# A change to a kernel

A Trainium2 kernel in raw Bass. Each change is traced through the code before it is run; then its result is given, and at the end why.

## The inputs

The reference program's inputs, by name, type and shape:

~~~text
x: float32 [32, 64, 128]
ctx_1024: float32 [32, 1601, 128]
mask_BxS2_bf1: bool [32, 1601]
L0_xattn_self_out_w: float32 [128, 128]
L0_xattn_self_out_b: float32 [128]
L0_xattn_cross_in_w: float32 [384, 128]
L0_xattn_cross_in_b: float32 [384]
L0_xattn_cross_out_w: float32 [128, 128]
L0_xattn_cross_out_b: float32 [128]
L0_xattn_ln1_g: float32 [128]
L0_xattn_ln1_b: float32 [128]
L0_xattn_ln2_g: float32 [128]
L0_xattn_ln2_b: float32 [128]
L0_xattn_ln3_g: float32 [128]
L0_xattn_ln3_b: float32 [128]
L0_xattn_ffn_w1: float32 [512, 128]
L0_xattn_ffn_b1: float32 [512]
L0_xattn_ffn_w2: float32 [128, 512]
L0_xattn_ffn_b2: float32 [128]
L0_attn_Wq: float32 [128, 128]
L0_attn_Wk: float32 [128, 128]
L0_attn_Wv: float32 [128, 128]
L0_attn_Wo: float32 [128, 128]
L0_attn_fmq_w: float32 [16, 16]
L0_attn_fmq_b: float32 [16]
L0_attn_fmk_w: float32 [16, 16]
L0_attn_fmk_b: float32 [16]
L0_attn_rms_w: float32 [16]
L0_ffn_Wr: float32 [128, 8]
L0_ffn_br: float32 [8]
L0_ffn_W1: float32 [8, 128, 192]
L0_ffn_b1: float32 [8, 192]
L0_ffn_W2: float32 [8, 192, 128]
L0_ffn_b2: float32 [8, 128]
L1_xattn_Wq: float32 [1024, 128]
L1_xattn_Wkv: float32 [2048, 128]
L1_xattn_Wout: float32 [128, 1024]
L1_xattn_b_out: float32 [128]
L1_attn_wq: float32 [128, 128]
L1_attn_bq: float32 [128]
L1_attn_wk: float32 [128, 128]
L1_attn_bk: float32 [128]
L1_attn_wv: float32 [128, 128]
L1_attn_bv: float32 [128]
L1_attn_wg: float32 [128, 128]
L1_attn_bg: float32 [128]
L1_attn_wo: float32 [128, 128]
L1_attn_bo: float32 [128]
L1_attn_wd: float32 [16, 128]
L1_attn_bd: float32 [16]
L1_attn_gamma: float32 [128]
L1_attn_beta: float32 [128]
L1_ffn_Wr: float32 [128, 8]
L1_ffn_br: float32 [8]
L1_ffn_W1: float32 [8, 128, 512]
L1_ffn_b1: float32 [8, 512]
L1_ffn_W2: float32 [8, 128, 512]
L1_ffn_b2: float32 [8, 512]
L1_ffn_W3: float32 [8, 512, 128]
L1_ffn_b3: float32 [8, 128]
~~~

## The kernel

This version passes the check below. Parts that the changes do not touch are left out, as marked.

~~~python
from contextlib import ExitStack
import numpy as np
import concourse.bass as bass
from concourse import mybir
P = 128
B, L, D = 32, 64, 128
S = 1601
PAIRS = B // 2
G = 4
GROUPS = PAIRS // G
H = 16
HD = D // H
# ... lines 13 to 15 left out
XD = 64
# ... lines 17 to 19 left out
E = 8
F0 = 512
# ... lines 22 to 24 left out
FT = F2 // P
# ... lines 26 to 38 left out
AX = mybir.AxisListType.X
STAGES = 9
def layout(items):
    at, n = {}, 0
    for name, w in items:
        at[name] = (n, w)
        n += w
    return at, n
W_ITEMS = [("self_out", D), ("c_wq", 4 * P), ("c_wk", P), ("c_wv", D), ("c_out", D), ("ffn1", F0), ("ffn2", F0),
# ... lines 48 to 57 stand in the diff
           ("low", 1), ("ones", 1), ("own", 2), ("shift", 2 * HD), ("diag", 4 * L), ("num_a", L), ("num_b", L),
           ("den_a", L), ("den_b", L),
           ("causal", L), ("rot", P), ("cos", L), ("sin", L), ("cosq", L), ("sinq", L), ("dist", L), ("head4", 4),
           ("off2", 2),
           ("twice", 2 * P), ("minus", P)]
C_AT, C_N = layout(C_ITEMS)
def constants():
    p = np.arange(P)
    t = {}
    t["ident"] = np.eye(P)
# ... lines 68 to 80 left out
    col = np.arange(4 * L)[None] // L
    t["diag"] = np.where(col < 3, (row[:, None] // HV == col) & (row[:, None] < 3 * HV), row[:, None] < HV)
# ... lines 83 to 113 left out
def build(nc, A, out, stages=STAGES):
    ctx = ExitStack()
    with ctx:
        c = Shared()
        c.nc, c.A, c.out = nc, A, out
        c.sem = lambda name: ctx.enter_context(nc.semaphore(name))
        sb = lambda name, shape, dt=F32: ctx.enter_context(nc.sbuf_tensor(name, shape, dt))
        c.ps = ctx.enter_context(nc.psum_tensor("banks", [P, 8, 512], F32))
        c.w = sb("weights", [P, W_N])
        c.r = sb("rows", [P, R_N])
# ... lines 124 to 126 left out
        c.xT = sb("xT", [P, PAIRS + 1, D])
# ... lines 128 to 134 left out
        c.eps = sb("eps", [P, 1])
        c.power = sb("minus_half", [P, 1])
        c.ARENA = 33000
        c.arena = sb("arena", [P, c.ARENA])
        def W(name, a=0, b=None):
            s, n = W_AT[name]
            return c.w[:, s + a:s + (n if b is None else b)]
        def R(name):
            s, n = R_AT[name]
            return c.r[:, s:s + n]
        def C(name, a=0, b=None):
            s, n = C_AT[name]
            return c.c[:, s + a:s + (n if b is None else b)]
        c.W, c.R, c.C = W, R, C
# ... lines 149 to 153 left out
        for n, segment in enumerate(segments):
# ... lines 155 to 160 left out
            c.sem = new_sem
# ... lines 162 to 166 left out
def run_segment(c, parts, last):
    nc = c.nc
    before = []
    for m in parts:
        m.before, before = before, m.after
    with nc.Block() as block:
        def run(kind, eng):
            for m in parts:
                fn = m.engines.get(kind)
# ... lines 176 to 203 left out
    def f32(self, *shape):
        n = int(np.prod(shape))
        v = self.c.arena[:, self.at:self.at + n]
        self.at += n
        assert self.at <= self.c.ARENA, self.at
        if len(shape) > 1:
            names = "abcdef"[:len(shape)]
            v = v.rearrange(f"p ({' '.join(names)}) -> p {' '.join(names)}", **dict(zip(names[1:], shape[1:])))
        return v
# ... lines 213 to 221 left out
def nth(g, j, per=G):
    return g * per + (j + 1)
# ... lines 224 to 227 left out
def setup(c):
    A = c.A
    m = Stage()
    constant = c.sem("constants_set")
    def sp(eng):
        eng.dma_start(c.w[:], A["weights"]).then_inc(c.loaded, 16)
        eng.dma_start(c.r[:], A["rows"]).then_inc(c.loaded, 16)
        eng.dma_start(c.c[:], A["consts"]).then_inc(c.loaded, 16)
        eng.dma_start(c.x[:], A["x"].rearrange("(i b) l d -> (b l) i d", b=2)).then_inc(c.loaded, 16)
    def pool(eng):
        eng.memset(c.xT[:, PAIRS, :], 0.0).then_inc(constant, 1)
        eng.memset(c.one[:], 1.0).then_inc(constant, 1)
        eng.memset(c.dec[:], -5.0 * LN2).then_inc(constant, 1)
        eng.memset(c.eps[:], EPS).then_inc(constant, 1)
        eng.memset(c.power[:], -0.5).then_inc(constant, 1)
    m.engines = dict(sp=sp, pool=pool)
    m.after = [(c.loaded, 64), (constant, 5)]
    return m
def settle(c, dve):
    n = c.spared % 64
    dve.memset(c.spare[:, n:n + 1], 0.0)
    c.spared += 1
def wait_if(eng, sem, value):
    if value > 0:
        eng.wait_ge(sem, value)
# ... lines 253 to 255 left out
        self.stats = k.f32(G, 6)
        self.mv = k.f32(G, 2)
        self.rstd = k.f32(G, 1)
        self.s_stats, self.s_mv, self.s_rstd = (c.sem(f"{name}_{n}") for n in ("stats", "mean_var", "rstd"))
        self.log = k.f32(G)
        self.s_log = c.sem(f"{name}_log")
        self.ready = c.sem(f"{name}_ready")
        if affine:
            self.s_n, self.s_g = c.sem(f"{name}_normed"), c.sem(f"{name}_scaled")
    def dve(self, eng, g, src, dst, wait=None):
# ... lines 266 to 286 left out
    def act(self, eng, g):
        eng.wait_ge(self.s_mv, g * G + G)
        eng.activation(self.log, self.mv[:, :, 1], ACT.Ln, bias=self.c.eps[:, 0:1]).then_inc(self.s_log, 1)
        eng.wait_ge(self.s_log, g + 1)
        eng.activation(self.rstd[:, :, 0], self.log, ACT.Exp, scale=-0.5).then_inc(self.s_rstd, 1)
# ... lines 292 to 294 left out
        self.stats, self.mv = k.f32(PAIRS, 6), k.f32(PAIRS, 2)
        self.var, self.rstd = k.f32(PAIRS), k.f32(PAIRS)
        self.s_stats, self.s_mv, self.s_var, self.s_rstd, self.ready = (
            c.sem(f"{name}_{n}") for n in ("stats", "mean_var", "var", "rstd", "normed"))
# ... lines 299 to 306 left out
    def pool(self, eng):
        for g in range(GROUPS):
            r = slice(g * G, g * G + G)
            eng.wait_ge(self.s_mv, g * G + G)
            eng.tensor_tensor(self.var[:, r], self.mv[:, r, 1], self.c.eps[:].to_broadcast([P, G]), ALU.add).then_inc(self.s_var, 1)
            eng.wait_ge(self.s_var, g + 1)
            eng.tensor_tensor(self.rstd[:, r], self.var[:, r], self.c.power[:].to_broadcast([P, G]),
                              ALU.pow).then_inc(self.s_rstd, 1)
# ... lines 315 to 319 left out
class Turn:
    def __init__(self, c, name):
        self.c = c
        self.ps, self.ready = c.sem(f"{name}_psum"), c.sem(f"{name}_ready")
    def pe(self, eng, g, src, bank, made):
        for j in range(G):
            eng.wait_ge(made, nth(g, j))
            eng.transpose(bank(j), src(j), self.c.C("ident")).then_inc(self.ps, 1)
    def act(self, eng, g, bank, dst, **kw):
        for j in range(G):
            eng.wait_ge(self.ps, nth(g, j))
            eng.activation(dst(j), bank(j), ACT.Identity if kw else ACT.Copy, **kw).then_inc(self.ready, 1)
# ... lines 332 to 404 left out
def self_attention(c):
    m = Stage()
    k = Carver(c)
    N = PAIRS
    scale = D ** -0.5
# ... lines 410 to 417 left out
    oT = k.f32(G * D)
    stats, mv, var, rstd = k.f32(G, 6), k.f32(G, 2), k.f32(G), k.f32(G)
# ... lines 420 to 423 left out
    grp = lambda buf, g: buf[:, g * G:(g + 1) * G, :].rearrange("p i d -> p (i d)")
    QUAD = (0, 2, 1, 3)
    LAST = N + 6
    def pe(eng):
        def scores(i, y):
            bank = 2 * (i % 2)
# ... lines 430 to 443 left out
        def turn(i):
            wait_if(eng, s["probs"], i)
            if i == 0:
                eng.wait_ge(s["xT"], GROUPS)
            eng.wait_ge(s["all_exps"], i + 1)
            eng.wait_ge(s["rest_exps"], i + 1)
            for n in range(HP):
                o = c.ps[:, 4 + n // 4, (n % 4) * P:(n % 4 + 1) * P]
                r = slice(n * P, (n + 1) * P)
                eng.matmul(o, all_e[:, i % 2, r], c.C("ident"), start=True, stop=False)
                mm = eng.matmul(o, rest_e[:, i % 2, r], c.C("minus"), start=False, stop=True)
            mm.then_inc(s["probs_psum"], 1)
# ... lines 456 to 487 left out
        for g in range(GROUPS):
            bank = 4 + g % 2
# ... lines 490 to 518 left out
    def act(eng):
        def spread_keys(g):
            eng.wait_ge(s["xT"], g + 1)
            for h in range(4):
                eng.activation(keys[:, g * G:(g + 1) * G, :, h, :].rearrange("p i b q -> p (i b) q"),
                               grp(c.xT, g).rearrange("p (x q) -> p x q", q=L), ACT.Copy,
                               scale=c.C("head4")[:, h:h + 1]).then_inc(s["keys"], 1)
# ... lines 526 to 534 left out
        def copy_scores(i):
            bank = 2 * (i % 2)
# ... lines 537 to 576 left out
    def pool(eng):
        eng.memset(vals.rearrange("p i b h e d -> p (i b h e d)"), 0.0).then_inc(s["preset"], 1)
        eng.wait_ge(s["preset"], 1)
        for h2 in range(2):
            r = slice(h2 * L, (h2 + 1) * L)
            eng.memset(vals[r, :, :, :, h2, HD:HV].rearrange("p i b h d -> p (i b h) d"), 1.0).then_inc(s["preset"], 1)
        eng.wait_ge(s["preset"], 3)
        norms.pool(eng)
        for g in range(GROUPS):
            eng.wait_ge(s["mean_var"], 4 * g + 4)
            wait_if(eng, s["normed"], 4 * g)
            eng.tensor_tensor(var, mv[:, :, 1], c.eps[:].to_broadcast([P, G]), ALU.add).then_inc(s["var"], 1)
            eng.wait_ge(s["var"], g + 1)
            eng.tensor_tensor(rstd, var, c.power[:].to_broadcast([P, G]), ALU.pow).then_inc(s["rstd"], 1)
    def dve(eng):
# ... lines 592 to 615 left out
        def measure(g):
            eng.wait_ge(s["proj"], g + 1)
            for j in range(G):
                eng.bn_stats(stats[:, j, :], c.ps[:, 7, j * D:(j + 1) * D]).then_inc(s["stats"], 1)
            for j in range(G):
                eng.wait_ge(s["stats"], nth(g, j))
                settle(c, eng)
                eng.bn_aggr(mv[:, j, :], stats[:, j, :]).then_inc(s["mean_var"], 1)
# ... lines 624 to 641 left out
    m.engines = dict(pe=pe, dve=dve, act=act, pool=pool)
    m.after = [(s["yT"], GROUPS)]
    return m
def cross_attention_0(c):
    m = Stage()
    scale = HD ** -0.5
# ... lines 648 to 662 left out
    sem = lambda n: c.sem(f"x0_{n}")
# ... lines 664 to 686 left out
    def sp(eng):
        def load_ctx(i, b):
            bb, made = i * 2 + b, i * 8 + 4 * b - 4
# ... lines 690 to 751 left out
    def pe(eng):
# ... lines 753 to 810 left out
        def scores(i, v, st):
# ... lines 812 to 816 left out
            bank = 2 + 2 * (at % 2)
# ... lines 818 to 895 left out
    def dve(eng):
        def queries(i, b):
            eng.wait_ge(q_ps, i * 2 + b + 1)
            wait_if(eng, q_spread, i * 4 + 2 * b)
            eng.tensor_tensor(qf, c.ps[:, 7, 0:4 * L].rearrange("p (s q) -> p s q", q=L), spread(c.W("c_bq"), L),
                              ALU.add).then_inc(q_made, 1)
# ... lines 902 to 912 left out
        def spread_max(i, v):
# ... lines 914 to 919 left out
            eng.tensor_tensor(mxs[:, :, 1], mx, mxs[:, :, 0], ALU.subtract).then_inc(mx_low, 1)
# ... lines 921 to 923 left out
            eng.tensor_tensor(o, c.C("shift").rearrange("p (h d) -> p h d", h=2).unsqueeze(1).to_broadcast([P, 4, 2, HD]),
                              mxs.unsqueeze(3).to_broadcast([P, 4, 2, HD]), ALU.mult).then_inc(l_made, 1)
# ... lines 926 to 929 left out
        def mask_mix(i, v):
            n = unit_no(i, v)
            eng.wait_ge(o_ps, n + 1)
            eng.tensor_tensor(om[:].rearrange("p h q -> p (h q)"), c.ps[:, 6, 0:4 * L], c.C("diag"),
                              ALU.mult).then_inc(o_masked, 1)
            eng.wait_ge(o_masked, n + 1)
            eng.tensor_reduce(s1, om[:, 0:3, :].rearrange("p h q -> p q h"), AX, ALU.add).then_inc(s1_made, 1)
        def final(i, v):
            n = unit_no(i, v)
            b, r = v // 2, slice(v % 2 * L, v % 2 * L + L)
# ... lines 940 to 942 left out
            eng.tensor_tensor(c.o[r, i, b * L:(b + 1) * L], c.ps[r, 7, 0:L], rd[r, :], ALU.mult).then_inc(f_out, 1)
        eng.tensor_copy(unit, c.C("ident")).then_inc(unit_made, 1)
        eng.memset(lt.rearrange("p s n -> p (s n)"), 0.0).then_inc(l_zero, 1)
        for b in range(2):
            eng.tensor_copy(k4[:, b].rearrange("p s n -> p (s n)"), c.C("ones").to_broadcast([P, 4 * (S + 1)]))\
# ... lines 948 to 979 left out
    def act(eng):
        def keys(i, b, n):
# ... lines 982 to 984 left out
            eng.activation(kf[:, a:z], c.ps[:, 7, 0:z - a], ACT.Identity, bias=c.W("c_bk")).then_inc(k_copied, 1)
# ... lines 986 to 993 left out
        def exps(i, v, st):
            at = 7 * v + st
            eng.wait_ge(st_ps, i * 28 + at + 1)
            bank = 2 + 2 * (at % 2)
            w, n = (P, 512) if st < STEPS - 1 else (KL, 256)
            eng.activation(pr[0:w, at % 4, :].rearrange("p (x n) -> p x n", x=2)[:, :, 0:n], c.ps[0:w, bank:bank + 2, 0:n],
                           ACT.Exp, scale=scale).then_inc(p_made, 1)
# ... lines 1001 to 1015 left out
                                values(*((i, 1) if v == 0 else (i + 1, 0)), n)
                        elif more:
                            keys(i + 1, v // 2, n)
        pairs(eng, body)
    m.engines = dict(sp=sp, pool=pool, pe=pe, dve=dve, act=act)
    m.after = [(f_out, PAIRS * UNITS)]
    return m
def rows(buf):
    return lambda j: buf[:, j, :]
# ... lines 1025 to 1086 stand in the diff
    m = Stage()
    k = Carver(c)
    N = PAIRS
    xn, on = c.y, c.o
    wq, wk = k.f32(D), k.f32(D)
    off = k.f32(2, 2)
    nbk = k.f32(1)
    norms = Norms(c, k, "la_pre")
# ... lines 1095 to 1098 left out
    sq, oT = k.f32(G * D), k.f32(GROUPS, G * D)
    ss, lg, rr = k.f32(N * LH), k.f32(N * LH), k.f32(N * LH)
    s = {n: c.sem(f"la_{n}") for n in (
        "fold_psum", "folded", "offsets", "turned", "xT", "q_psum", "k_psum", "v_psum", "q_made", "k_made", "v_made",
        "attn_psum", "attn", "mix", "heads", "squares", "sums", "logs", "rstd", "scaled", "weighted", "oT_psum", "oT",
        "out_psum", "x_ready")}
    grp = lambda buf, g: buf[:, g * G:(g + 1) * G, :].rearrange("p i d -> p (i d)")
    by_head = lambda a: a.rearrange("p (h d) -> p h d", d=LD)
    def pe(eng):
        eng.matmul(c.ps[:, 0, 0:D], c.W("l_wq"), c.W("l_fq"), start=True, stop=True)
        eng.matmul(c.ps[:, 0, D:2 * D], c.W("l_wk"), c.W("l_fk"), start=True, stop=True).then_inc(s["fold_psum"], 1)
        for g in range(GROUPS):
            for j in range(G):
                i = g * G + j
                eng.wait_ge(norms.ready, i + 1)
                mm = eng.transpose(c.ps[:, 4 + g, j * P:(j + 1) * P], xn[:, i, :], c.C("ident"))
            mm.then_inc(s["turned"], 1)
        def project(g):
            if g == 0:
                eng.wait_ge(s["folded"], 3)
                eng.wait_ge(s["xT"], GROUPS)
            wait_if(eng, s["q_made"], 4 * g)
            eng.matmul(c.ps[:, 5, :], wq, grp(c.xT, g), start=True, stop=True).then_inc(s["q_psum"], 1)
            wait_if(eng, s["k_made"], 2 * g)
            eng.matmul(c.ps[:, 6, :], wk, grp(c.xT, g), start=True, stop=True).then_inc(s["k_psum"], 1)
            wait_if(eng, s["v_made"], g)
            for j in range(G):
                mm = eng.matmul(c.ps[:, 7, j * D:(j + 1) * D], c.xT[:, g * G + j, :], c.W("l_wv"), start=True, stop=True)
            mm.then_inc(s["v_psum"], 1)
        def attend(g):
            eng.wait_ge(s["q_made"], 4 * g + 4)
            eng.wait_ge(s["k_made"], 2 * g + 2)
            for half in range(2):
                wait_if(eng, s["attn"], 4 * (g - 1) + 2 * half + 2)
                for j in range(G):
                    for f in range(2):
                        for b in range(2):
                            for r in (2 * half, 2 * half + 1):
                                h = slice(HR * r, HR * r + HR)
# ... lines 1138 to 1142 left out
        def mix(g):
# ... lines 1144 to 1146 left out
            for j in range(G):
                for h in range(LH):
                    for b in range(2):
                        r = slice(b * L, (b + 1) * L)
# ... lines 1151 to 1163 left out
        for g in range(GROUPS + 1):
            if g < GROUPS:
                eng.wait_ge(s["weighted"], g + 1)
                for j in range(G):
                    mm = eng.transpose(c.ps[:, g, j * P:(j + 1) * P], on[:, g * G + j, :], c.C("ident"))
                mm.then_inc(s["oT_psum"], 1)
            if g > 0:
                eng.wait_ge(s["oT"], g)
                for j in range(G):
                    mm = eng.matmul(c.ps[:, 3 + g, j * D:(j + 1) * D], oT[:, g - 1, j * P:(j + 1) * P], c.W("l_wo"),
                                    start=True, stop=True)
                mm.then_inc(s["out_psum"], 1)
    def act(eng):
# ... lines 1177 to 1179 left out
        eng.activation(nbk, c.W("l_bk"), ACT.Copy, scale=-1.0).then_inc(s["folded"], 1)
        for g in range(GROUPS):
            eng.wait_ge(s["turned"], g + 1)
            eng.activation(grp(c.xT, g), c.ps[:, 4 + g, :], ACT.Copy).then_inc(s["xT"], 1)
# ... lines 1184 to 1186 left out
        for g in range(GROUPS):
            eng.wait_ge(s["q_psum"], g + 1)
            for f in range(2):
                for h in range(2):
                    eng.activation(qs[:, g, f, :, h, :], cols(c.ps[:, 5, :]), ACT.Exp, scale=1.0 - 2.0 * f,
                                   bias=off[:, f, h:h + 1]).then_inc(s["q_made"], 1)
            eng.wait_ge(s["k_psum"], g + 1)
            for f, b in ((0, c.W("l_bk")), (1, nbk)):
                eng.activation(kf[:, g, f, :], c.ps[:, 6, :], ACT.Exp, scale=1.0 - 2.0 * f, bias=b).then_inc(s["k_made"], 1)
        eng.wait_ge(s["sums"], GROUPS)
        eng.activation(lg, ss, ACT.Ln, scale=1.0 / LD, bias=c.eps[:, 0:1]).then_inc(s["logs"], 1)
        eng.wait_ge(s["logs"], 1)
        eng.activation(rr, lg, ACT.Exp, scale=-0.5).then_inc(s["rstd"], 1)
        for g in range(GROUPS):
            eng.wait_ge(s["oT_psum"], g + 1)
            eng.activation(oT[:, g, :], c.ps[:, g, :], ACT.Copy).then_inc(s["oT"], 1)
    def pool(eng):
        norms.pool(eng)
    def dve(eng):
        one = lambda n: c.W(n).to_broadcast([P, 2])
        eng.tensor_tensor(off[:, 0, :], c.C("off2"), one("l_bq"), ALU.add).then_inc(s["offsets"], 1)
        eng.tensor_tensor(off[:, 1, :], c.C("off2"), one("l_bq"), ALU.subtract).then_inc(s["offsets"], 1)
# ... lines 1209 to 1211 left out
        def values(g):
            eng.wait_ge(s["v_psum"], g + 1)
            eng.tensor_copy(grp(v, g), c.ps[:, 7, :]).then_inc(s["v_made"], 1)
        def masked(g):
            for r in range(4):
                eng.wait_ge(s["attn_psum"], 2 * g + r // 2 + 1)
                wait_if(eng, s["mix"], g - 1)
                eng.tensor_tensor(at[:, g % 2, r, :].rearrange("p (x q) -> p x q", q=L),
                                  c.ps[:, r, :].rearrange("p (x q) -> p x q", q=L), spread(c.C("causal"), 2 * G, 1),
                                  ALU.mult).then_inc(s["attn"], 1)
        def squares(g):
            eng.wait_ge(s["mix"], g + 1)
            eng.tensor_copy(grp(on, g), c.ps[:, 4, :]).then_inc(s["heads"], 1)
            eng.wait_ge(s["heads"], g + 1)
            wait_if(eng, s["sums"], g)
            eng.tensor_tensor(sq, grp(on, g), grp(on, g), ALU.mult).then_inc(s["squares"], 1)
            eng.wait_ge(s["squares"], g + 1)
            eng.tensor_reduce(ss[:, g * G * LH:(g + 1) * G * LH], by_head(sq), AX, ALU.add).then_inc(s["sums"], 1)
# ... lines 1230 to 1235 left out
        eng.wait_ge(s["rstd"], 1)
        for g in range(GROUPS):
# ... lines 1238 to 1242 left out
            eng.tensor_tensor(o, o, c.R("rms").unsqueeze(1).to_broadcast([P, G, D]), ALU.mult).then_inc(s["weighted"], 1)
        for g in range(GROUPS):
            eng.wait_ge(s["out_psum"], g + 1)
            eng.tensor_tensor(grp(c.x, g), c.ps[:, 4 + g, :], grp(c.x, g), ALU.add).then_inc(s["x_ready"], 1)
    m.engines = dict(pe=pe, dve=dve, act=act, pool=pool)
    m.after = [(s["x_ready"], GROUPS)]
    return m
def mixture(c, layer):
# ... lines 1251 to 1253 left out
    N = PAIRS
    if layer == 1:
        w1, w2, w3 = k.f32(E * F1), None, k.f32(2 * E * D)
        units, bias, router, row = U1, "m1_b1", "r1", "br1"
        need = lambda e: [(3 * e // 2, 2 * e), (3 * e // 2 + 1, 2 * e + 1)]
    else:
        w1, w2, w3 = k.f32(E * F2), k.f32(E * F2), k.f32(E * FT * D)
        units, bias, router, row = E * FT, "m2_b1", "r2", "br2"
# ... lines 1262 to 1264 left out
    stats, mv, var, rstd = k.f32(N, 6), k.f32(N, 2), k.f32(N), k.f32(N)
# ... lines 1266 to 1269 left out
    NH = 4
    hT = k.f32(NH, G * P)
# ... lines 1272 to 1278 left out
    xT = lambda g: c.xT[:, g * G:(g + 1) * G, :].rearrange("p i d -> p (i d)")
# ... lines 1280 to 1284 left out
    def pe(eng):
# ... lines 1286 to 1298 left out
        def hidden(g, u):
            n = g * units + u
            w = slice(u * P, (u + 1) * P)
            wait_if(eng, s["hidden"], n - 1)
            if layer == 1:
                eng.matmul(c.ps[:, n % 2, :], w1[:, w], xT(g), start=True, stop=True).then_inc(s["hidden_psum"], 1)
            else:
                bk = 2 * (n % 2)
                eng.matmul(c.ps[:, bk, :], w1[:, w], xT(g), start=True, stop=True)
                eng.matmul(c.ps[:, bk + 1, :], w2[:, w], xT(g), start=True, stop=True).then_inc(s["hidden_psum"], 1)
        def results(g, e):
            n = g * E + e
            wait_if(eng, s["out_added"], n - 1)
            eng.wait_ge(s["hidden"], g * units + need(e)[-1][0] + 1)
            for j in range(G):
                for x, (u, wo) in enumerate(need(e)):
                    mm = eng.matmul(c.ps[:, 4 + e % 2, j * P:(j + 1) * P], hT[:, (g * units + u) % NH, j * P:(j + 1) * P],
                                    w3[:, wo * D:(wo + 1) * D], start=x == 0, stop=x == len(need(e)) - 1)
            mm.then_inc(s["out_psum"], 1)
# ... lines 1318 to 1339 left out
    def act(eng):
        for g in range(GROUPS):
            eng.wait_ge(s["turned_psum"], g + 1)
            eng.activation(xT(g), c.ps[:, g, :], ACT.Copy).then_inc(s["xT"], 1)
        eng.wait_ge(s["shifted"], 1)
        eng.activation(ex.rearrange("p i e -> p (i e)"), lg.rearrange("p i e -> p (i e)"), ACT.Exp).then_inc(s["exps"], 1)
        def weights():
            eng.wait_ge(s["combT_psum"], 1)
            eng.activation(combT, c.ps[:, 7, 0:P], ACT.Copy).then_inc(s["combT"], 1)
        for n in range(GROUPS * units):
            u = n % units
            if n == need(1)[-1][0] + 2:
                weights()
            eng.wait_ge(s["hidden_psum"], n + 1)
            if layer == 1:
                free_hidden(eng, n)
                eng.activation(hT[:, n % NH, :], c.ps[:, n % 2, :], ACT.Gelu, bias=c.W(bias, u, u + 1)).then_inc(s["hidden"], 1)
            else:
                wait_if(eng, s["hidden"], n - 1)
                eng.activation(gate[:, n % 2, :], c.ps[:, 2 * (n % 2), :], ACT.Silu,
                               bias=c.W(bias, u, u + 1)).then_inc(s["gate"], 1)
    def pool(eng):
        eng.wait_ge(s["mean_var"], N)
        eng.tensor_tensor(var, mv[:, :, 1], c.eps[:].to_broadcast([P, N]), ALU.add).then_inc(s["var"], 1)
        eng.wait_ge(s["var"], 1)
        eng.tensor_tensor(rstd, var, c.power[:].to_broadcast([P, N]), ALU.pow).then_inc(s["rstd"], 1)
    def dve(eng):
# ... lines 1367 to 1418 left out
        def results(g, e):
            n = g * E + e
            eng.wait_ge(s["out_psum"], n + 1)
            wait_if(eng, s["out_added"], n)
            if e == 2:
                eng.wait_ge(s["bias_added"], g + 1)
            for j in range(G):
                i = g * G + j
                x = c.x[:, i, :]
                last = eng.scalar_tensor_tensor(out=x, in0=c.ps[:, 4 + e % 2, j * P:(j + 1) * P], scalar=comb[:, i, e:e + 1],
                                                in1=x, op0=ALU.mult, op1=ALU.add)
            last.then_inc(s["out_added"], 1)
            if e == 1:
                eng.wait_ge(s["bias_psum"], g + 1)
                eng.wait_ge(s["out_added"], n + 1)
                x = c.x[:, g * G:(g + 1) * G, :].rearrange("p i d -> p (i d)")
                eng.tensor_tensor(x, c.ps[:, 6, :], x, ALU.add).then_inc(s["bias_added"], 1)
# ... lines 1436 to 1451 left out
    m.engines = dict(sp=sp, pe=pe, dve=dve, act=act, pool=pool)
    m.after = [(s["out_added"], GROUPS * E), (s["bias_added"], GROUPS)]
# ... lines 1454 to 1456 left out
def queries_1(c):
# ... lines 1458 to 1461 left out
    pre, turn = Norm(c, k, "q1_pre"), Turn(c, "q1_xT")
# ... lines 1463 to 1465 left out
    def pe(eng):
        eng.wait_ge(s["w_loaded"], 16)
        for a in range(2):
            if a == 1:
                eng.wait_ge(s["folded"], 4)
            for q in range(4):
                for h2 in range(2):
                    r = slice(h2 * XD, (h2 + 1) * XD)
                    for x in range(2):
                        hp = 2 * q + x
                        mm = eng.matmul(c.ps[:, 2 * q + h2, x * D:(x + 1) * D], w[r, 2 * a, hp * D:(hp + 1) * D],
                                        w[r, 2 * a + 1, hp * D:(hp + 1) * D], start=True, stop=True)
                mm.then_inc(s["fold_psum"], 1)
        eng.wait_ge(s["folded"], 8)
        for g in range(GROUPS):
            turn.pe(eng, g, rows(xn), lambda j: c.ps[:, 2 * j, 0:P], pre.ready)
    def act(eng):
        for a, dst in ((0, c.fold), (1, c.foldv)):
            for q in range(4):
                eng.wait_ge(s["fold_psum"], 4 * a + q + 1)
                eng.activation(dst[:, 4 * q:4 * q + 4, :].rearrange("p (x h) d -> p h x d", h=2),
                               c.ps[:, 2 * q:2 * q + 2, 0:2 * D].rearrange("p h (x d) -> p h x d", x=2),
                               ACT.Copy).then_inc(s["folded"], 1)
        for g in range(GROUPS):
            pre.act(eng, g)
            turn.act(eng, g, lambda j: c.ps[:, 2 * j, 0:P], lambda j: c.xT[:, g * G + j, :])
    def dve(eng):
        for g in range(GROUPS):
            pre.dve(eng, g, lambda j: c.x[:, g * G + j, :], rows(xn), wait=lambda j: wait_if(eng, turn.ready, g * G))
    m.engines = dict(sp=sp, pe=pe, dve=dve, act=act)
    m.after = [(turn.ready, PAIRS), (s["folded"], 8)]
    return m
def cross_attention_1(c):
    m = Stage()
    scale = XD ** -0.5
# ... lines 1501 to 1512 left out
    st = k.f32(2, KT, QU)
# ... lines 1514 to 1528 left out
    rows = st[:, 0, 0:4, :].rearrange("p t q -> p (t q)")
    sem = lambda n: c.sem(f"x1_{n}")
    two = lambda n: [sem(f"{n}{i}") for i in range(2)]
    ctxT_loaded, mask_loaded, ctx_loaded = sem("ctxT_loaded"), sem("mask_loaded"), two("ctx_loaded")
    preset, unit_made, mask_turned, hidden = sem("preset"), sem("unit_made"), sem("mask_turned"), sem("mask_ready")
# ... lines 1534 to 1536 left out
    p_ps, mx_made, mx_high, mx_low, m_ps = (sem(f"max_{n}") for n in ("turned", "made", "high", "low", "spread"))
# ... lines 1538 to 1561 left out
    def pool(eng):
# ... lines 1563 to 1573 left out
        def add(v, j):
# ... lines 1575 to 1766 left out
        eng.tensor_scalar(first_acc, c.R("x_b"), c.C("half")[:, 0:1], None, ALU.mult).then_inc(bias_ready, 1)
        eng.tensor_copy(unit, c.C("ident")).then_inc(unit_made, 1)
# ... lines 1769 to 1839 left out
    m.engines = dict(sp=sp, pool=pool, pe=pe, dve=dve, act=act)
    m.after = [(out_made, B)]
    return m
def rotary_attention(c):
    m = Stage()
    k = Carver(c)
    N = PAIRS
# ... lines 1847 to 1856 left out
    rs, vr, rstd = k.f32(2, G * H), k.f32(G * H), k.f32(G * H)
    sq, oT = k.f32(G * D), k.f32(G * D)
# ... lines 1859 to 1864 left out
    grp = lambda buf, g: buf[:, g * G:(g + 1) * G, :].rearrange("p i d -> p (i d)")
# ... lines 1866 to 1873 left out
    def pe(eng):
# ... lines 1875 to 1923 left out
        def scores(i, y):
            bank = 2 * (i % 2)
# ... lines 1926 to 1946 left out
        def turn(i):
            eng.wait_ge(s["exps"], i + 1)
            eng.wait_ge(s["probs"], i)
            if i == 0:
                eng.wait_ge(s["decay_e"], 1)
            for hp in range(HP):
                mm = eng.transpose(c.ps[:, 4 + hp // 4, (hp % 4) * P:(hp % 4 + 1) * P], sc[:, i % 2, hp * P:(hp + 1) * P],
                                   c.C("ident"))
            mm.then_inc(s["probs_psum"], 1)
# ... lines 1956 to 2014 left out
    def act(eng):
# ... lines 2016 to 2019 left out
        def spread_keys(g):
            eng.wait_ge(s["rotated"], g + 1)
            for h in range(4):
                eng.activation(keys[:, g * G:(g + 1) * G, :, h, :].rearrange("p i b q -> p (i b) q"),
                               kT[:, g % 2, :].rearrange("p (x q) -> p x q", q=L), ACT.Copy,
                               scale=c.C("head4")[:, h:h + 1]).then_inc(s["keys"], 1)
# ... lines 2026 to 2048 left out
        eng.activation(flat, flat, ACT.Identity, bias=c.one[:, 0:1]).then_inc(s["decay_e1"], 1)
# ... lines 2050 to 2052 left out
        eng.activation(flat, flat, ACT.Exp, scale=-8.0 * LN2, bias=c.dec[:, 0:1]).then_inc(s["decay_x"], 1)
        eng.wait_ge(s["decay_x"], 1)
        eng.activation(flat, flat, ACT.Ln, scale=-1.0, bias=c.one[:, 0:1]).then_inc(s["decay"], 1)
# ... lines 2056 to 2066 left out
        for t in range(LAST + 1):
            if 1 <= t <= N:
                copy(t - 1)
            for g in range(GROUPS):
                if t == 4 * g + 9:
                    eng.wait_ge(s["var_psum"], g + 1)
                    wait_if(eng, s["normed"], g)
                    eng.activation(vr, c.ps[:, 7, 0:G * H], ACT.Ln, bias=c.eps[:, 0:1]).then_inc(s["logs"], 1)
                    eng.wait_ge(s["logs"], g + 1)
                    eng.activation(rstd, vr, ACT.Exp, scale=-0.5).then_inc(s["rstd"], 1)
                if t == 4 * g + 12:
                    eng.wait_ge(s["oT_psum"], g + 1)
                    wait_if(eng, s["out_psum"], g)
                    eng.activation(oT, c.ps[:, 7, :], ACT.Copy).then_inc(s["oT"], 1)
            if t < N:
                exps(t)
    def pool(eng):
        eng.memset(vals.rearrange("p i b h e d -> p (i b h e d)"), 0.0).then_inc(s["preset"], 1)
        eng.wait_ge(s["preset"], 1)
        for h2 in range(2):
            r = slice(h2 * L, (h2 + 1) * L)
            eng.memset(vals[r, :, :, :, h2, HD:HV].rearrange("p i b h d -> p (i b h) d"), 1.0).then_inc(s["preset"], 1)
        eng.wait_ge(s["preset"], 3)
        norms.pool(eng)
        def distances(i):
            eng.wait_ge(s["decay"], 1)
            wait_if(eng, s["scores"], i - 1)
            for x in range(2):
                eng.tensor_tensor(heads(dd[:, i % 2, x * 512:(x + 1) * 512], LH), spread(c.C("dist"), LH, 1),
                                  spread(dk[:, i, x * LH:(x + 1) * LH], L), ALU.mult).then_inc(s["dist"], 1)
        for i in range(N):
            distances(i)
    def dve(eng):
# ... lines 2100 to 2104 left out
        for g in range(GROUPS):
            eng.wait_ge(s["proj"], g + 1)
            wait_if(eng, s["rotated"], g)
            for n, b, f in ((0, "a_bq", "q"), (1, "a_bk", "")):
                eng.scalar_tensor_tensor(out=cols(ta[:, n, :]), in0=cols(c.ps[:, 2 * n, :]), scalar=c.W(b),
                                         in1=table("cos" + f), op0=ALU.add, op1=ALU.mult).then_inc(s["rot_a"], 1)
            for n, f in ((0, "q"), (1, "")):
                eng.scalar_tensor_tensor(out=cols(tb[:, n, :]), in0=cols(c.ps[:, 2 * n + 1, :]), scalar=br[:, n:n + 1],
                                         in1=table("sin" + f), op0=ALU.add, op1=ALU.mult).then_inc(s["rot_b"], 1)
# ... lines 2114 to 2117 left out
            eng.tensor_tensor(kT[:, g % 2, :], ta[:, 1, :], tb[:, 1, :], ALU.add).then_inc(s["rotated"], 1)
# ... lines 2119 to 2122 left out
        def shift(i):
            bank = 2 * (i % 2)
            view = c.ps[:, bank:bank + 2, :].rearrange("p x (h q) -> p (x h) q", q=L)
# ... lines 2126 to 2129 left out
            eng.tensor_tensor(heads(sc[:, i % 2, :]), view, spread(mx[:, i % 2, :], L), ALU.subtract).then_inc(s["shifted"], 1)
        def divide(i):
# ... lines 2132 to 2135 left out
            eng.tensor_tensor(heads(on[:, i, :]), view[:, :, 0:HD], spread(rden[:, i % 2, :], HD), ALU.mult)\
               .then_inc(s["heads"], 1)
        def sums(g):
            eng.wait_ge(s["heads"], 4 * g + 4)
            wait_if(eng, s["mu_psum"], g)
            o3 = grp(on, g).rearrange("p (i d) -> p i d", d=D)
            eng.tensor_tensor(o3, o3, four(c.R("a_bv")), ALU.add).then_inc(s["biased"], 1)
            eng.wait_ge(s["biased"], g + 1)
            eng.tensor_reduce(rs[:, 0, :], by_head(grp(on, g)), AX, ALU.add).then_inc(s["rowsum"], 1)
        def centre(g):
            eng.wait_ge(s["mu_psum"], g + 1)
            o = by_head(grp(on, g))
            eng.tensor_tensor(o, o, spread(c.ps[:, 7, 0:G * H], HD), ALU.subtract).then_inc(s["centred"], 1)
            eng.wait_ge(s["centred"], g + 1)
            eng.tensor_tensor(sq, grp(on, g), grp(on, g), ALU.mult).then_inc(s["squares"], 1)
            eng.wait_ge(s["squares"], g + 1)
            wait_if(eng, s["var_psum"], g)
            eng.tensor_reduce(rs[:, 1, :], by_head(sq), AX, ALU.add).then_inc(s["sqsum"], 1)
        def scale(g):
            o = grp(on, g)
            o3 = o.rearrange("p (i d) -> p i d", d=D)
            eng.wait_ge(s["rstd"], g + 1)
            eng.tensor_tensor(by_head(o), by_head(o), spread(rstd, HD), ALU.mult).then_inc(s["normed"], 1)
            eng.wait_ge(s["normed"], g + 1)
            eng.tensor_tensor(o3, o3, four(c.R("a_g")), ALU.mult).then_inc(s["g1"], 1)
            eng.wait_ge(s["g1"], g + 1)
            eng.tensor_tensor(o3, o3, four(c.R("a_b")), ALU.add).then_inc(s["g2"], 1)
            eng.wait_ge(s["g2"], g + 1)
            eng.wait_ge(s["gate"], g + 1)
            eng.tensor_tensor(o, o, grp(gate, g), ALU.mult).then_inc(s["gated"], 1)
        def add(g):
            eng.wait_ge(s["out_psum"], g + 1)
            eng.tensor_tensor(grp(c.x, g), c.ps[:, 7, :], grp(c.x, g), ALU.add).then_inc(s["x_ready"], 1)
        for t in range(LAST + 1):
# ... lines 2170 to 2173 left out
            for g in range(GROUPS):
# ... lines 2175 to 2178 left out
                if t == 4 * g + 9:
                    scale(g)
                if t == 4 * g + 14:
                    add(g)
    m.engines = dict(pe=pe, dve=dve, act=act, pool=pool)
    m.after = [(s["x_ready"], GROUPS)]
# ... lines 2185 to 2187 left out
_INS = ["x", "ctxT", "ctx", "mask", "weights", "rows", "consts", "m1w1", "m1w2", "m1bo", "m2w1", "m2w2", "m2w3", "m2bo", "xw"]
def kernel(**inputs):
# ... lines 2190 to 2193 left out
    v = {n: _np.asarray(a) for n, a in inputs.items()}
# ... lines 2195 to 2198 left out
    def col(a):
        return a.reshape(-1, 1) if a.shape[0] == P else _np.tile(a, P // a.shape[0]).reshape(-1, 1)
# ... lines 2201 to 2229 left out
    w = dict(self_out=v["L0_xattn_self_out_w"].T, c_wq=wq, c_wk=ciw[D + kq].T, c_wv=ciw[2 * D:].T,
             c_out=v["L0_xattn_cross_out_w"].T, ffn1=v["L0_xattn_ffn_w1"].T, ffn2=rows_of(v["L0_xattn_ffn_w2"].T),
             l_wq=v["L0_attn_Wq"], l_wk=v["L0_attn_Wk"], l_wv=v["L0_attn_Wv"].T, l_wo=v["L0_attn_Wo"].T,
             l_fq=blocks(v["L0_attn_fmq_w"].T), l_fk=blocks(v["L0_attn_fmk_w"].T),
             r1=v["L0_ffn_Wr"], r2=v["L1_ffn_Wr"], m1_b1=rows_of(v["L0_ffn_b1"].reshape(-1, 1)),
             m2_b1=rows_of(v["L1_ffn_b1"].reshape(-1, 1)),
             m2_b2=rows_of(v["L1_ffn_b2"].reshape(-1, 1)),
             a_wq=v["L1_attn_wq"], a_wqT=v["L1_attn_wq"].T, a_wk=v["L1_attn_wk"], a_wkT=v["L1_attn_wk"].T,
# ... lines 2238 to 2246 stand in the diff
    ctx = v["ctx_1024"]
    a = dict(
        x=v["x"], ctx=ctx, ctxT=_np.ascontiguousarray(ctx.transpose(0, 2, 1)),
        mask=v["mask_BxS2_bf1"].view(_np.uint8),
        weights=_np.concatenate([w[n].reshape(P, width) for n, width in W_ITEMS], 1),
        rows=_np.broadcast_to(_np.concatenate([row(v[r[n]], width) for n, width in R_ITEMS])[None], (P, R_N)),
        consts=constants(),
        m1w1=v["L0_ffn_W1"].transpose(1, 0, 2).reshape(P, E * F1), m1w2=halves(v["L0_ffn_W2"]),
# ... lines 2255 to 2269 left out
    return res.results[0]["out_x"]
~~~

## The check

Each version is built for the chip and then run in the instruction-level simulator with its race detector on. The run must end, and the outputs must be finite and agree with the reference within bounds. A version can fail by a data race, a semaphore race, a deadlock, NaN or inf, wrong values, a read of memory that it has not written, or a refusal by the build. The simulator fills memory that was never written with NaN and refuses most reads of bytes that still belong to an earlier tile.

## Change 1, to the kernel above

~~~diff
--- before.py
+++ after.py
@@ -48,10 +48,10 @@
            ("l_wq", D), ("l_wk", D), ("l_wv", D), ("l_wo", D), ("l_fq", D), ("l_fk", D),
            ("r1", E), ("r2", E), ("m1_b1", U1), ("m2_b1", E * FT), ("m2_b2", E * FT),
            ("a_wq", D), ("a_wqT", D), ("a_wk", D), ("a_wkT", D), ("a_wv", D), ("a_wg", D), ("a_wd", H), ("a_wo", D),
-           ("c_bq", 4), ("c_bk", 1), ("c_bv", 1), ("ffn_b1", F0 // P), ("l_bq", 1), ("l_bk", 1), ("ln1_gc", 1), ("ln1_bc", 1), ("a_bq", 1), ("a_bk", 1)]
+           ("c_bq", 4), ("c_bk", 1), ("c_bv", 1), ("ffn_b1", F0 // P), ("l_bq", 1), ("l_bk", 1), ("ln1_gc", 1), ("ln1_bc", 1), ("ln2_gc", 1), ("ln2_bc", 1),
+           ("c_out_bc", 1), ("ffn_b2c", 1), ("a_bq", 1), ("a_bk", 1)]
 W_AT, W_N = layout(W_ITEMS)
-R_ITEMS = [("self_out_b", D), ("c_out_b", D), ("ln2_g", D), ("ln2_b", D),
-           ("ln3_g", D), ("ln3_b", D), ("ffn_b2", D), ("rms", D), ("x_b", D), ("a_bv", D), ("a_bg", D),
+R_ITEMS = [("self_out_b", D), ("ln3_g", D), ("ln3_b", D), ("rms", D), ("x_b", D), ("a_bv", D), ("a_bg", D),
            ("a_bd", H), ("a_bo", D), ("a_g", D), ("a_b", D), ("br1", E), ("br2", E)]
 R_AT, R_N = layout(R_ITEMS)
 C_ITEMS = [("ident", P), ("head8", H), ("head16", LH), ("stack", L), ("half", 2), ("avg64", P), ("avg512", P),
@@ -1025,62 +1025,159 @@
 def feed_forward(c):
     m = Stage()
     k = Carver(c)
-    oT, t, x2, t2 = k.f32(G, D), k.f32(G, D), k.f32(G, D), k.f32(G, D)
-    x2T, hT = k.f32(G * P), k.f32(F0 // P, G * P)
-    ln2, ln3 = Norm(c, k, "ff_ln2", ("ln2_g", "ln2_b")), Norm(c, k, "ff_ln3", ("ln3_g", "ln3_b"))
-    turn = Turn(c, "ff_xT")
-    s = {n: c.sem(f"ff_{n}") for n in ("o_copied", "proj", "biased", "hidden_psum", "hidden", "out_psum",
-                                       "summed", "summed_biased", "x_ready")}
-    A_, B_ = (lambda j: c.ps[:, 2 * j, 0:P]), (lambda j: c.ps[:, 2 * j + 1, 0:P])
-    Y_ = lambda j: c.ps[:, 4 + j, 0:P]
+    FU = F0 // P
+    oT, yT = k.f32(2, G * P), k.f32(2, G * P)
+    n2 = k.f32(2, G, D)
+    x2T, x2Tb = k.f32(2, G * P), k.f32(2, G * P)
+    hT = k.f32(2, FU, G * P)
+    xb, t = k.f32(2, G, D), k.f32(2, G, D)
+    b2 = k.f32(1)
+    st2, mv2, var2, rstd2 = k.f32(2, G, 6), k.f32(2, G, 2), k.f32(2, G), k.f32(2, G)
+    st3, mv3, var3, rstd3 = k.f32(2, G, 6), k.f32(2, G, 2), k.f32(2, G), k.f32(2, G)
+    s = {n: c.sem(f"ff_{n}") for n in (
+        "o_copied", "y_copied", "b2_made", "proj", "stats2", "mean_var2", "var2", "rstd2", "normed2", "turned", "x2T", "x2Tb",
+        "hidden_psum", "hidden", "out_psum", "stats3", "mean_var3", "var3", "rstd3", "centred", "x_biased", "x_ready")}
+    grp = lambda buf, g: buf[:, g * G:(g + 1) * G, :].rearrange("p i d -> p (i d)")
+    PROJ, TURN, HIDDEN, OUT = 0, 2, 4, 6
+    pair = lambda bank, j: c.ps[:, bank, j * P:(j + 1) * P]
     def pe(eng):
-        for g in range(GROUPS):
-            wait_if(eng, s["x_ready"], g * G)
-            for j in range(G):
-                eng.wait_ge(s["o_copied"], nth(g, j))
-                eng.matmul(A_(j), oT[:, j, :], c.W("c_out"), start=True, stop=False)
-                eng.matmul(A_(j), c.xT[:, g * G + j, :], c.C("ident"), start=False, stop=True).then_inc(s["proj"], 1)
-            turn.pe(eng, g, rows(x2), B_, ln2.ready)
-            eng.wait_ge(turn.ready, g * G + G)
-            for f in range(F0 // P):
-                eng.matmul(c.ps[:, f, :], c.W("ffn1", f * P, (f + 1) * P), x2T, start=True,
-                           stop=True).then_inc(s["hidden_psum"], 1)
-            eng.wait_ge(s["hidden"], (g + 1) * (F0 // P))
-            for j in range(G):
-                for f in range(F0 // P):
-                    mm = eng.matmul(Y_(j), hT[:, f, j * P:(j + 1) * P], c.W("ffn2", f * D, (f + 1) * D),
-                                    start=f == 0, stop=f == F0 // P - 1)
-                mm.then_inc(s["out_psum"], 1)
+        def proj(g):
+            eng.wait_ge(s["o_copied"], g + 1)
+            eng.wait_ge(s["y_copied"], g + 1)
+            wait_if(eng, s["normed2"], G * (g - 1))
+            for j in range(G):
+                w = slice(j * P, (j + 1) * P)
+                eng.matmul(pair(PROJ + g % 2, j), oT[:, g % 2, w], c.W("c_out"), start=True, stop=False)
+                mm = eng.matmul(pair(PROJ + g % 2, j), yT[:, g % 2, w], c.C("ident"), start=False, stop=True)
+            mm.then_inc(s["proj"], 1)
+        def turn(g):
+            eng.wait_ge(s["normed2"], G * g + G)
+            wait_if(eng, s["x2T"], g - 1)
+            wait_if(eng, s["x2Tb"], g - 1)
+            for j in range(G):
+                mm = eng.transpose(pair(TURN + g % 2, j), n2[:, g % 2, j, :], c.C("ident"))
+            mm.then_inc(s["turned"], 1)
+        def hidden(g, f):
+            if f == 0:
+                eng.wait_ge(s["x2T"], g + 1)
+            wait_if(eng, s["hidden"], g * FU + f - 1)
+            eng.matmul(c.ps[:, HIDDEN + f % 2, :], c.W("ffn1", f * P, (f + 1) * P), x2T[:, g % 2, :], start=True,
+                       stop=True).then_inc(s["hidden_psum"], 1)
+        def results(g):
+            eng.wait_ge(s["x2Tb"], g + 1)
+            eng.wait_ge(s["hidden"], (g + 1) * FU)
+            wait_if(eng, s["centred"], G * (g - 1))
+            for j in range(G):
+                w = slice(j * P, (j + 1) * P)
+                eng.matmul(pair(OUT + g % 2, j), x2Tb[:, g % 2, w], c.C("ident"), start=True, stop=False)
+                for f in range(FU):
+                    mm = eng.matmul(pair(OUT + g % 2, j), hT[:, g % 2, f, w], c.W("ffn2", f * D, (f + 1) * D), start=False,
+                                    stop=f == FU - 1)
+            mm.then_inc(s["out_psum"], 1)
+        proj(0)
+        proj(1)
+        turn(0)
+        for g in range(GROUPS):
+            hidden(g, 0)
+            hidden(g, 1)
+            if g + 2 < GROUPS:
+                proj(g + 2)
+            hidden(g, 2)
+            hidden(g, 3)
+            if g + 1 < GROUPS:
+                turn(g + 1)
+            results(g)
     def act(eng):
-        for g in range(GROUPS):
-            wait_if(eng, s["x_ready"], g * G)
-            for j in range(G):
-                eng.activation(oT[:, j, :], c.o[:, g * G + j, :], ACT.Identity,
-                               bias=c.W("c_bv")).then_inc(s["o_copied"], 1)
-            ln2.act(eng, g)
-            turn.act(eng, g, B_, lambda j: x2T[:, j * P:(j + 1) * P])
-            for f in range(F0 // P):
-                eng.wait_ge(s["hidden_psum"], g * (F0 // P) + f + 1)
-                eng.activation(hT[:, f, :], c.ps[:, f, :], ACT.Gelu, bias=c.W("ffn_b1", f, f + 1)).then_inc(s["hidden"], 1)
-            ln3.act(eng, g)
+        def inputs(g):
+            wait_if(eng, s["proj"], g - 1)
+            eng.activation(oT[:, g % 2, :], grp(c.o, g), ACT.Identity, bias=c.W("c_bv")).then_inc(s["o_copied"], 1)
+            eng.activation(yT[:, g % 2, :], grp(c.xT, g), ACT.Identity, bias=c.W("c_out_bc")).then_inc(s["y_copied"], 1)
+        def turned(g):
+            eng.wait_ge(s["turned"], g + 1)
+            wait_if(eng, s["hidden_psum"], (g - 1) * FU)
+            eng.activation(x2T[:, g % 2, :], c.ps[:, TURN + g % 2, :], ACT.Identity, scale=c.W("ln2_gc"), bias=c.W("ln2_bc"))\
+               .then_inc(s["x2T"], 1)
+            eng.wait_ge(s["b2_made"], 1)
+            wait_if(eng, s["out_psum"], g - 1)
+            eng.activation(x2Tb[:, g % 2, :], c.ps[:, TURN + g % 2, :], ACT.Identity, scale=c.W("ln2_gc"), bias=b2)\
+               .then_inc(s["x2Tb"], 1)
+        def gelu(g, f):
+            eng.wait_ge(s["hidden_psum"], g * FU + f + 1)
+            wait_if(eng, s["out_psum"], g - 1)
+            eng.activation(hT[:, g % 2, f, :], c.ps[:, HIDDEN + f % 2, :], ACT.Gelu, bias=c.W("ffn_b1", f, f + 1))\
+               .then_inc(s["hidden"], 1)
+        inputs(0)
+        inputs(1)
+        turned(0)
+        for g in range(GROUPS):
+            gelu(g, 0)
+            if g + 2 < GROUPS:
+                inputs(g + 2)
+            for f in range(1, FU):
+                gelu(g, f)
+            if g + 1 < GROUPS:
+                turned(g + 1)
+    def pool(eng):
+        def rstd(n, var, mv, out, g):
+            eng.wait_ge(s[f"mean_var{n}"], G * g + G)
+            eng.tensor_tensor(var[:, g % 2, :], mv[:, g % 2, :, 1], c.eps[:].to_broadcast([P, G]), ALU.add)\
+               .then_inc(s[f"var{n}"], 1)
+            eng.wait_ge(s[f"var{n}"], g + 1)
+            eng.tensor_tensor(out[:, g % 2, :], var[:, g % 2, :], c.power[:].to_broadcast([P, G]), ALU.pow)\
+               .then_inc(s[f"rstd{n}"], 1)
+        def bias_x(g):
+            wait_if(eng, s["x_ready"], G * (g - 1))
+            eng.tensor_tensor(xb[:, g % 2], c.x[:, g * G:(g + 1) * G, :],
+                              c.R("ln3_b").unsqueeze(1).to_broadcast([P, G, D]), ALU.add).then_inc(s["x_biased"], 1)
+        bias_x(0)
+        rstd(2, var2, mv2, rstd2, 0)
+        bias_x(1)
+        rstd(2, var2, mv2, rstd2, 1)
+        for g in range(GROUPS):
+            if g + 2 < GROUPS:
+                rstd(2, var2, mv2, rstd2, g + 2)
+            rstd(3, var3, mv3, rstd3, g)
+            if g + 2 < GROUPS:
+                bias_x(g + 2)
     def dve(eng):
-        for g in range(GROUPS):
-            for j in range(G):
-                eng.wait_ge(s["proj"], nth(g, j))
-                eng.tensor_tensor(t[:, j, :], A_(j), c.R("c_out_b"), ALU.add).then_inc(s["biased"], 1)
-            ln2.dve(eng, g, rows(t), rows(x2), wait=lambda j: eng.wait_ge(s["biased"], nth(g, j)))
-            for j in range(G):
-                eng.wait_ge(s["out_psum"], nth(g, j))
-                eng.tensor_tensor(t2[:, j, :], Y_(j), x2[:, j, :], ALU.add).then_inc(s["summed"], 1)
-            for j in range(G):
-                eng.wait_ge(s["summed"], nth(g, j))
-                eng.tensor_tensor(t2[:, j, :], t2[:, j, :], c.R("ffn_b2"), ALU.add).then_inc(s["summed_biased"], 1)
-            ln3.dve(eng, g, rows(t2), rows(t), wait=lambda j: eng.wait_ge(s["summed_biased"], nth(g, j)))
-            for j in range(G):
-                eng.wait_ge(ln3.ready, nth(g, j))
-                x = c.x[:, g * G + j, :]
-                eng.tensor_tensor(x, x, t[:, j, :], ALU.add).then_inc(s["x_ready"], 1)
-    m.engines = dict(pe=pe, dve=dve, act=act)
+        def measure(n, g, bank, made, st, mv):
+            eng.wait_ge(s[made], g + 1)
+            if n == 3:
+                wait_if(eng, s["rstd3"], g - 1)
+            for j in range(G):
+                eng.bn_stats(st[:, g % 2, j, :], pair(bank + g % 2, j)).then_inc(s[f"stats{n}"], 1)
+            for j in range(G):
+                eng.wait_ge(s[f"stats{n}"], nth(g, j))
+                settle(c, eng)
+                eng.bn_aggr(mv[:, g % 2, j, :], st[:, g % 2, j, :]).then_inc(s[f"mean_var{n}"], 1)
+        def norm2(g):
+            eng.wait_ge(s["rstd2"], g + 1)
+            wait_if(eng, s["turned"], g - 1)
+            for j in range(G):
+                eng.tensor_scalar(n2[:, g % 2, j, :], pair(PROJ + g % 2, j), mv2[:, g % 2, j, 0:1], rstd2[:, g % 2, j:j + 1],
+                                  ALU.subtract, ALU.mult).then_inc(s["normed2"], 1)
+        def norm3(g):
+            for j in range(G):
+                eng.wait_ge(s["mean_var3"], nth(g, j))
+                eng.scalar_tensor_tensor(out=t[:, g % 2, j, :], in0=pair(OUT + g % 2, j), scalar=mv3[:, g % 2, j, 0:1],
+                                         in1=c.R("ln3_g"), op0=ALU.subtract, op1=ALU.mult).then_inc(s["centred"], 1)
+            eng.wait_ge(s["rstd3"], g + 1)
+            eng.wait_ge(s["x_biased"], g + 1)
+            for j in range(G):
+                eng.wait_ge(s["centred"], nth(g, j))
+                eng.scalar_tensor_tensor(out=c.x[:, g * G + j, :], in0=t[:, g % 2, j, :], scalar=rstd3[:, g % 2, j:j + 1],
+                                         in1=xb[:, g % 2, j, :], op0=ALU.mult, op1=ALU.add).then_inc(s["x_ready"], 1)
+        eng.tensor_tensor(b2, c.W("ln2_bc"), c.W("ffn_b2c"), ALU.add).then_inc(s["b2_made"], 1)
+        for g in range(2):
+            measure(2, g, PROJ, "proj", st2, mv2)
+            norm2(g)
+        for g in range(GROUPS):
+            if g + 2 < GROUPS:
+                measure(2, g + 2, PROJ, "proj", st2, mv2)
+                norm2(g + 2)
+            measure(3, g, OUT, "out_psum", st3, mv3)
+            norm3(g)
+    m.engines = dict(pe=pe, dve=dve, act=act, pool=pool)
     m.after = [(s["x_ready"], PAIRS)]
     return m
 def linear_attention(c):
@@ -2238,9 +2335,11 @@
              a_wv=v["L1_attn_wv"].T, a_wg=v["L1_attn_wg"].T, a_wo=v["L1_attn_wo"].T, a_wd=v["L1_attn_wd"].T,
              c_bq=bq, c_bk=col(cib[D + kq]), c_bv=col(cib[2 * D:]), ffn_b1=rows_of(v["L0_xattn_ffn_b1"].reshape(-1, 1)),
              l_bq=col(v["L0_attn_fmq_b"]), l_bk=col(v["L0_attn_fmk_b"]), ln1_gc=col(v["L0_xattn_ln1_g"]), ln1_bc=col(v["L0_xattn_ln1_b"]),
+             ln2_gc=col(v["L0_xattn_ln2_g"]), ln2_bc=col(v["L0_xattn_ln2_b"]), c_out_bc=col(v["L0_xattn_cross_out_b"]),
+             ffn_b2c=col(v["L0_xattn_ffn_b2"]),
              a_bq=col(v["L1_attn_bq"]), a_bk=col(v["L1_attn_bk"]))
-    r = dict(self_out_b="L0_xattn_self_out_b", c_out_b="L0_xattn_cross_out_b", ln2_g="L0_xattn_ln2_g", ln2_b="L0_xattn_ln2_b", ln3_g="L0_xattn_ln3_g",
-             ln3_b="L0_xattn_ln3_b", ffn_b2="L0_xattn_ffn_b2", rms="L0_attn_rms_w", x_b="L1_xattn_b_out",
+    r = dict(self_out_b="L0_xattn_self_out_b", ln3_g="L0_xattn_ln3_g",
+             ln3_b="L0_xattn_ln3_b", rms="L0_attn_rms_w", x_b="L1_xattn_b_out",
              a_bv="L1_attn_bv", a_bg="L1_attn_bg", a_bo="L1_attn_bo", a_g="L1_attn_gamma", a_b="L1_attn_beta",
              br1="L0_ffn_br", br2="L1_ffn_br", a_bd="L1_attn_bd")
     row = lambda a, n: _np.tile(a, n // a.shape[0])
~~~

### Trace

1. Hunks, in order.
- `W_ITEMS` gains `ln2_gc`, `ln2_bc`, `c_out_bc`, `ffn_b2c`, one column each. `R_ITEMS` loses `c_out_b`, `ln2_g`, `ln2_b`, `ffn_b2`.
- `feed_forward` is rewritten. Group buffers become two-deep (`oT yT n2 x2T x2Tb hT xb t`), with `b2` and the statistics. Banks are PROJ 0/1, TURN 2/3, HIDDEN 4/5 and OUT 6/7. There are 22 new semaphores, and Pool joins the stage.
- The `w` and `r` dictionaries follow the new names.

2. Names. Each new `W_ITEMS` entry has a key in `w`, built by `col(...)`. For a 128-long vector, `col` gives `a.reshape(-1, 1)`, which is channel on partition. The removed row names were read by the removed code (`c.R("c_out_b")`, the `ln2` `Norm` tuple, `c.R("ffn_b2")`), and no printed line still asks for them. Rows shrink by 512 columns and weights grow by 4.

3. Arena. Eight large buffers: `oT`, `yT`, `n2`, `x2T`, `x2Tb`, `xb` and `t` at 1024 elements each, plus `hT` at 4096. That makes 11264, and the statistics add about 160, against 33000. The semaphore count falls: the old stage had 9 plus 7 for each affine norm plus 2, which is 25, against 22.

4. Arithmetic. The old LN2 input was o-projection + y + `c_out_b`. Now `yT` is `grp(c.xT, g)` plus `c_out_bc`. Since `c.xT` has channels on partitions, the per-partition bias is the right axis, and the matmul with `ident` turns it back. `n2` is the plain normalised value; after the transpose, `scale=c.W("ln2_gc"), bias=c.W("ln2_bc")` is again per channel. `x2Tb` uses `b2 = ln2_bc + ffn_b2c`, so OUT holds x2 + `ffn_b2c` + FFN, the same sum as before. `norm3` gives ((v - mean) * ln3_g) * rstd + (x + ln3_b), which equals the old result.

5. PSUM groups. In `proj`, each `pair(bank, j)` is opened with `start=True` and finished before the next j opens. The Trainium skill's PSUM page says a first matmul clears bits over the whole bank but leaves data. Since j=0 has finished accumulating when j=1 clears, nothing is lost. `results` has the same nesting, five matmuls per j.

6. Can PE overwrite a bank still being read?
- PROJ: `proj(2)` waits `normed2 >= 4`, all of `norm2(0)`, the last reader of bank 0. `proj(3)` waits 8.
- TURN: `turn(2)` waits `x2T >= 1` and `x2Tb >= 1`, both ACT reads of bank 2. `turn(3)` waits 2 and 2.
- HIDDEN: number n = 4g+f waits `hidden >= n-1`. The previous use was n-2, whose Gelu makes the count n-1. The last, n=15, waits 14.
- OUT: `results(2)` waits `centred >= 4`, the first loop of `norm3(0)`; the second loop reads only SBUF. `results(3)` waits 8.
Each wait covers the whole bank, so no two engines meet in one.

7. SBUF reuse on the PE/ACT side. `inputs(2)` waits `proj >= 1`; the increment is on the last matmul, and the TensorE page has matmuls complete in program order. `turned(2)` waits `hidden_psum >= 4` (readers of `x2T` slot 0) and `out_psum >= 1` (`x2Tb`). `gelu(2, f)` waits `out_psum >= 1` for `hT`. Reads after writes: `hidden(g, 0)` waits `x2T >= g+1`; `results` waits `x2Tb >= g+1` and `hidden >= 4(g+1)`; `b2` is guarded by `b2_made`.

8. DVE and Pool reuse.
- `n2`: `norm2(2)` waits `turned >= 1`.
- `mv2` slot 0 at g=2: Pool read it before `rstd2 >= 1`, which `norm2(0)` awaited.
- `rstd2` slot 0: Pool rewrites it after `mean_var2 >= 12`, which follows `proj(2)`, which waited `normed2 >= 4`.
- `mv3`: `measure(3, 2)` waits `rstd3 >= 1`.
- `rstd3` slot 0 is read by the second loop of `norm3(0)`. Pool's `bias_x(2)` waits `x_ready >= 4` before it reaches `rstd(3, ..., 2)`, so the readers are finished.
- `xb` slot 0: that same wait closes it.
- `t` slot 0: is its rewrite at `norm3(2)` ordered after the reads of `norm3(0)`? `norm3(1)` waits `rstd3 >= 2`, which Pool posts after its `x_ready >= 4` wait. Ordered through semaphores.

9. Same-engine reads after writes. The VectorE page warns that DRAIN does not make these safe. `bn_aggr` waits `stats` at nth(g, j); `norm2` reads `mv2` after `rstd2 >= g+1`, which implies all four `mean_var2`; `norm3` waits `mean_var3` then `centred`. Pool's pow waits `var{n} >= g+1`. Each counter has one incrementing engine, so no wait can be met by a foreign increment.

10. Could the order deadlock?
- PE runs proj 0, 1, then `turn(0)` (`normed2 >= 4`). ACT runs inputs 0, 1, then `turned(0)`. DVE posts `b2` and the two early norms, with Pool rstd2(0) and rstd2(1) ahead of anything blocked.
- g=0: hidden 0 and 1 are issued, then `proj(2)` needs `inputs(2)`, which sits right after `gelu(0,0)` and needs only `proj >= 1`. DVE `measure(2, 2)` then goes, Pool rstd2(2) is next, and `norm2(2)` finishes. PE continues with hidden 2 and 3, `turn(1)` (`normed2 >= 8`) and `results(0)`, and `measure(3, 0)` follows.
- Pool posts rstd3(0), then `bias_x(2)` waits `x_ready >= 4`; DVE's `norm3(0)` needs only `rstd3 >= 1` and `x_biased >= 1`. No cycle.
- g=1: `proj(3)` needs `inputs(3)` after `gelu(1,0)`. `turn(2)` needs `normed2 >= 12`, already posted by DVE in its g=0 trip.
- g=2: `turn(3)` needs `normed2 >= 16`. DVE reaches `norm2(3)` after `norm3(0)`, and Pool reaches rstd2(3) after `bias_x(2)`, so it resolves. `results(2)` needs `centred >= 4`.
- g=3: `results(3)` needs `centred >= 8`, from `norm3(1)`. `x_ready` ends at 16, matching `m.after`.

11. Operand legality. Pool touches only SBUF: `mv`, `var`, `rstd`, `eps`, `power`, `c.x`, `c.r`, `xb`. Every DVE instruction has at most one PSUM tensor: `tensor_scalar` from `pair(PROJ...)` with two fp32 pointer scalars, and `scalar_tensor_tensor` with `in1=c.R("ln3_g")` in SBUF. ACT takes scale and bias as `[P,1]` columns, which the ScalarE page allows.

12. Stage boundary. Pool's wait on the previous stage is in `run_segment`'s omitted lines; the printed `m.before, before = before, m.after` applies to the stage, whatever its engines. At the end, `x_ready` 16 follows every `results`, hence every ACT and PE read of the arena.

13. Weighing. No fault was found. The riskiest access is the rewriting of `rstd3`, `xb` and `t` slots two groups later, closed by `wait_if(eng, s["x_ready"], G * (g - 1))` in Pool's order. The version should pass.

Verdict before the run: it passes the check (chance of passing: 90 in 100).

### Result

The version passed the check. It also gave the right result on a Trainium2 chip.

## Why change 1 passed

A near version failed with a data race:

~~~text
RaceCondition: Single-core race (core 0)
READ(arena) without proper synchronization with prior op WRITE(arena) which is DVE instruction #2252, but this READ is only synchronized with DVE instructions through #2250.
Prior Instruction I-18329 : DVE BNStatsAggregate out=[dt.float32@arena_set+11393:[[33000, 128], [1, 2]]] in=[dt.float32@arena_set+11345:[[33000, 128], [1, 6]]]  update:S[ff_mean_var3]++1
[cut]
~~~

From that version to this one:

~~~diff
--- before.py
+++ after.py
@@ -1159,4 +1159,5 @@
         def norm3(g):
             for j in range(G):
+                eng.wait_ge(s["mean_var3"], nth(g, j))
                 eng.scalar_tensor_tensor(out=t[:, g % 2, j, :], in0=pair(OUT + g % 2, j), scalar=mv3[:, g % 2, j, 0:1],
                                          in1=c.R("ln3_g"), op0=ALU.subtract, op1=ALU.mult).then_inc(s["centred"], 1)
~~~

The easiest place to break is `norm3`. Its `scalar_tensor_tensor` takes `mv3[:, g % 2, j, 0:1]` as a scalar, and DVE's own `bn_aggr` in `measure(3, ...)` has just written it. The first loop comes before `eng.wait_ge(s["rstd3"], g + 1)`, so only `eng.wait_ge(s["mean_var3"], nth(g, j))` orders the read.

The near version lacks exactly that line. Its message names a `BNStatsAggregate` writing arena column 11393 from 11345. Recounted, 11264 + 1 + 80 = 11345 is where `st3` starts and 11345 + 48 = 11393 is `mv3`, so this is j=0 in slot 0. The unordered reader is not printed; it is likely the first `scalar_tensor_tensor`. Synchronisation "through #2250" fits the last `stats3` wait: #2250 is the last `bn_stats`, with `settle` and then the aggregate #2252 after it.

The rule comes from the message, and the Trainium skill's VectorE page agrees that DRAIN makes no same-engine read-after-write safe. The same page says one intervening DVE op removed the stale read. Here at least three DVE instructions stand between each aggregate and its reader, so harm from the near version on a chip is unclear (not run).

The trace in hindsight. The forecast was right. Step 9 decided it: "`norm3` waits `mean_var3` then `centred`" names the wait whose absence made the near version race. Step 13 ranked another access as riskiest, the slot reuse of `rstd3`, `xb` and `t`; those waits do hold. The recounts agree: 7 × 1024 + 4096 = 11264, 161 further elements, 22 semaphores against 25, and `x_ready` ending at 16. Step 12 rested on left-out lines of `run_segment` for the engines' entry waits; the pass settles that only for this run.

To carry over. When a rewrite makes a DVE instruction read, as its scalar, a statistic that the same engine has just aggregated, check that a wait on the aggregate's own semaphore, a wait that implies it (as `rstd2` does in `norm2`) or an explicit drain stands before that read. A wait on the earlier `bn_stats` counter, or a later wait on `rstd`, does not order it.
